# A change to a kernel

A Trainium2 kernel in raw Bass. Each change is traced through the code before it is run; then its result is given, and at the end why.

## The kernel

This version passes the check below. Parts that the changes do not touch are left out, as marked.

~~~python
from contextlib import ExitStack
import concourse.bass as bass
from concourse import mybir
F32 = mybir.dt.float32
F32R = mybir.dt.float32r
BF16 = mybir.dt.bfloat16
I32 = mybir.dt.int32
U32 = mybir.dt.uint32
ALU = mybir.AluOpType
ACT = mybir.ActivationFunctionType
AX = mybir.AxisListType
P = 128
PASSES = ((0, 0), (0, 1), (1, 0))
EPS = 1e-5
GROUP_TILES = 3
GROUP = GROUP_TILES * P
class Signal:
    def __init__(self, sem, per=1, batches=None):
        self.sem, self.per, self.batches = sem, per, batches
    def at(self, batch, k=None):
        j, off = batch
        if self.batches and isinstance(j, int) and 2 * j + off >= self.batches:
            j, off, k = 0, self.batches - 1, None
        value = 2 * self.per * j + (self.per * off + (self.per if k is None else k))
        return max(value, 0) if isinstance(value, int) else value
# ... lines 26 to 28 left out
    def of(self, batch):
        return self.sems[batch[1] % 2]
    def at(self, batch):
        value = 16 * self.per * batch[0] + 16 * self.per * (batch[1] // 2 + 1)
        return max(value, 0) if isinstance(value, int) else value
def back(batch, k):
    return (batch[0], batch[1] - k)
def audio_tower(nc, x, wq, wk, wv, wo, gate_w, w1, w2, w3, sw1, sw2, sw3, expert_bias, cos, sin, out):
    NB, C3, D = x.shape
    C = C3 // 3
    E, _, HID = w1.shape
    HD = 64
    NH = wq.shape[0] // HD
    NKV = wk.shape[0] // HD
    G = NH // NKV
    QKV = (NH + 2 * NKV) * HD
    QK = (NH + NKV) * HD
    KC = D // P
    HC = 4
    HW = HID // HC
    HG = HID + E
    TOKENS = NB * C
    CAP = -(-TOKENS // GROUP) * GROUP + GROUP
    ENTRY = 2
    NOWHERE = 1 << 22
    TILES = (2 * TOKENS - E) // P + E
    TRIPLES, PAIRS = (TILES - E) // 3, E
    NG = TRIPLES + PAIRS
# ... lines 57 to 59 left out
    LAG = 3
    VW = HD + 1
# ... lines 62 to 65 left out
    with ExitStack() as ctx:
        def sem(name):
            return ctx.enter_context(nc.semaphore(name))
        def sbuf(name, shape, dt=F32, where=ctx):
            return where.enter_context(nc.sbuf_tensor(name, shape, dt))
# ... lines 71 to 74 left out
        ps = ctx.enter_context(nc.psum_tensor("ps", [P, 8, 512], F32))
        ident = sbuf("ident", [P, P])
        base = sbuf("base", [P, E])
        T = GROUP_TILES
        early = sbuf("early", [P, 2 * KC * HID])
        weights_raw = sbuf("weights_raw", [P, KC, D])
        entries = [sbuf(f"entries{p}", [P, T, ENTRY]) for p in range(2)]
        rows = [sbuf(f"rows{i}", [P, D]) for i in range(T)]
        group_row = sbuf("group_row", [1, NG], I32)
        group_expert = sbuf("group_expert", [1, NG], I32)
        number = sbuf("number", [1, NG])
        expert_f = sbuf("expert_f", [1, NG])
        row_f = sbuf("row_f", [1, NG])
# ... lines 88 to 93 left out
        sums = [sbuf(f"sums{q}", [1, 2, 2 * E]) for q in range(2)]
        kinds = sbuf("kinds", [1, 2, E + 1])
        skip = sbuf("skip", [1, 2, E])
        THIRD = 16
        ONE_THIRD = float((1 << THIRD) // 3 + 1)
        assert TILES * ((1 << THIRD) // 3 + 1) < 1 << 24
        assert 2 * 3 * D + D == 2 * KC * HID
        raws = (early[:, 0:KC * HID].rearrange("p (k h) -> p k h", k=KC),
# ... lines 102 to 115 stand in the diff
        w2s = resident("w2s", [P, HC, D])
        TAIL = HID - 3 * P
# ... lines 118 to 120 left out
        bias_t = sbuf("bias_t", [P, E], F32, tower)
        iota8 = sbuf("iota8", [P, E], F32, tower)
        tri = sbuf("tri", [P, P], BF16, tower)
        ones16 = sbuf("ones16", [P, P], BF16, tower)
        mhalf = sbuf("mhalf", [P, 1], F32, tower)
        tokf = sbuf("tokf", [P, 1], F32, tower)
        X = [early[:, p * 3 * D:(p + 1) * 3 * D].rearrange("p (a d) -> p a d", a=3) for p in range(2)]
# ... lines 128 to 134 left out
        x_in = dma_signal("x_in")
        x_scaled, qk_hi, qk_lo = signal("x_scaled"), signal("qk_hi"), signal("qk_lo")
# ... lines 137 to 145 stand in the diff
            raw_q = sbuf("raw_q", [P, KC, D], F32, c0)
            raw_k = sbuf("raw_k", [P, D], F32, c0)
# ... lines 148 to 155 left out
            jobs += [(raw_o[:, j, :], woT, P * j, o_in, 16) for j in range(KC)]
            direct = [(raw_1, w1g, w1_in, 32), (raw_3, w3s, w3_in, 16), (raw_2, w2s, w2_in, 48)]
# ... lines 158 to 165 stand in the diff
                                     ).then_inc(q_in, 16)
                    sp.dma_start(raw_k[:, :], wk).then_inc(kv_in, 16)
                    sp.dma_start(raw_v[:, :], wv).then_inc(kv_in, 16)
                    sp.dma_start(raw_o[:, :, :], wo.rearrange("(j p) d -> p j d", p=P)).then_inc(o_in, 16)
                    sp.dma_start(raw_1[:, :, 0:HID], sw1.rearrange("(k p) h -> p k h", p=P)).then_inc(w1_in, 16)
# ... lines 171 to 210 left out
                def _(dve):
# ... lines 212 to 218 left out
                    nc.vector.memset(kinds[:], 0.0).then_inc(s_set, 1)
                    for i in range(T):
                        nc.vector.memset(rows[i][:], 0.0).then_inc(s_set, 1)
                    dve.wait_ge(s_const2, 2)
                    nc.vector.tensor_copy(tri[:], trif[:]).then_inc(s_set, 1)
# ... lines 224 to 230 stand in the diff
                        if n < 2:
                            nc.vector.tensor_tensor(w[1][:], raw[:], w[0][:].bitcast(F32), ALU.subtract).then_inc(s_lo, 1)
# ... lines 233 to 235 left out
                    nc.vector.tensor_tensor(w2s[1][0:TAIL, 3, :], raw_2[0:TAIL, 3, :],
                                            w2s[0][0:TAIL, 3, :].bitcast(F32), ALU.subtract).then_inc(s_lo, 1)
                @block.tensor
                def _(pe):
# ... lines 240 to 254 stand in the diff
                    nc.scalar.activation(qk_high[0][0:C, :, :], X[0][0:C, 0:2, :], ACT.Copy).then_inc(qk_hi.sem, 1)
# ... lines 256 to 262 stand in the diff
                        nc.scalar.activation(w[0][:], raw[:], ACT.Copy).then_inc(s_hi, 1)
        def pair(name, shape, dt=F32):
# ... lines 265 to 267 left out
        def parts(name, shape):
            return one(name + "_hi", shape, F32R), one(name + "_lo", shape, F32R)
# ... lines 270 to 275 left out
        h = pair("h", [P, D])
        st1, ag1 = one("st1", [P, 6]), one("ag1", [P, 2])
# ... lines 278 to 284 stand in the diff
        prob = one("prob", [P, NKV, G * C])
# ... lines 286 to 288 left out
        h2 = pair("h2", [P, D])
        y = pair("y", [P, D])
        yT = parts("yT", [P, KC, P])
        th = one("th", [P, HID])
        ga = one("ga", [P, HID])
        gb = one("gb", [P, HID])
        hT = parts("hT", [P, HC, P])
        h3 = pair("h3", [P, D])
        nl, ex, se, rse = one("nl", [P, 1]), one("ex", [P, E]), one("se", [P, 1]), one("rse", [P, 1])
        sc, met, v8, i8 = one("sc", [P, E]), one("met", [P, E]), one("v8", [P, E]), one("i8", [P, E], U32)
        i2 = one("i2", [P, 2])
        oh = one("oh", [P, 2, E])
        m16 = one("m16", [P, E], BF16)
        junk = one("junk", [P, E])
        posb = one("posb", [P, E])
        slotf = one("slotf", [P, 2])
        slot = pair("slot", [P, 2], I32)
        entry = [pair(f"entry{k}_", [P, ENTRY]) for k in range(2)]
        h3_out, y_out = (dma_signal(n) for n in ("h3_out", "y_out"))
        scattered = dma_signal("scattered", 2)
        wo_ps, xT_ps, vT_ps, eT_ps = signal("wo_ps"), signal("xT_ps"), signal("vT_ps"), signal("eT_ps", KC)
        q_ps, yT_ps, kv_ps = signal("q_ps"), signal("yT_ps"), signal("kv_ps")
        up_ps, qk_ps, rT_ps, hT_ps = signal("up_ps", 2), signal("qk_ps", KC), signal("rT_ps"), signal("hT_ps")
        s_ps, o_ps, pv_ps, aT_ps = signal("s_ps", 2), signal("o_ps"), signal("pv_ps", 2), signal("aT_ps")
        rank_ps, dn_ps = signal("rank_ps"), signal("dn_ps")
        xT_hi, vT_hi, yT_hi, v_sb, th_sb = (signal(n) for n in ("xT_hi", "vT_hi", "yT_hi", "v_sb", "th_sb"))
        ex_sb, e_sb, qkT_hi, hT_hi = signal("ex_sb"), signal("e_sb", KC), signal("qkT_hi"), signal("hT_hi")
# ... lines 316 to 321 left out
        rope_sb, nl_sb, ga_sb, gb_sb = signal("rope_sb", 3), signal("nl_sb"), signal("ga_sb"), signal("gb_sb")
        qkT_lo, hT_lo, pick, m16_sb = signal("qkT_lo"), signal("hT_lo"), signal("pick", 12), signal("m16_sb")
        rden_sb, attn_sb, rz_sb = signal("rden_sb", 2), signal("attn_sb", 2), signal("rz_sb")
        e_lo = signal("e_lo", KC)
        h3_sb, aT_lo, place = signal("h3_sb"), signal("aT_lo"), signal("place", 5)
# ... lines 327 to 329 left out
        def alone(eng):
            eng.sem_inc(past, 1)
# ... lines 332 to 349 left out
        RANKS = D - 2 * E
        CAPF = 50.0
        TANH = 1.0 / (16.0 * CAPF)
        with nc.Block() as block:
# ... lines 354 to 400 left out
            def _(pe):
# ... lines 402 to 406 left out
                def step(t, has, n):
# ... lines 408 to 426 left out
                    def turn_weights(j):
# ... lines 428 to 431 left out
                        for i in range(KC):
                            last = nc.tensor.transpose(ps[:, j % 2, i * P:(i + 1) * P], e[:, i, j * P:(j + 1) * P],
# ... lines 434 to 438 left out
                    def attend(kv):
                        pe.wait_ge(p_sb.sem, p_sb.at(f, kv + 1))
                        for j in range(G):
                            last = nc.tensor.matmul(ps[0:C, 7 - kv, j * VW:(j + 1) * VW],
# ... lines 443 to 448 stand in the diff
                    if has(3):
                        pe.wait_ge(tanh_sb.sem, tanh_sb.at(f))
                        product(pe, ps[0:C, 7, 0:HID], yT, w3s, P, 0, HID, yT_lo.sem, yT_lo.at(g)).then_inc(up_ps.sem, 1)
# ... lines 452 to 454 left out
                    if has(0):
                        pe.wait_ge(x_in.of(t), x_in.at(t))
                        pe.wait_ge(qkT_lo.sem, qkT_lo.at(f))
                        for k in range(KC):
                            last = nc.tensor.transpose(ps[:, 2, k * C:(k + 1) * C],
# ... lines 460 to 465 left out
                    if has(2):
                        pe.wait_ge(v_sb.sem, v_sb.at(f))
                        pe.wait_ge(gb_sb.sem, gb_sb.at(g))
                        attend(0)
                        pe.wait_ge(ga_sb.sem, ga_sb.at(g))
                        attend(1)
                    if has(1):
# ... lines 473 to 478 stand in the diff
                        for k in range(3):
                            nc.tensor.transpose(ps[:, 2, k * C:(k + 1) * C], gb[0:C, k * P:(k + 1) * P],
                                                ident[0:C, 0:C])
                        nc.tensor.transpose(ps[0:TAIL, 2, 3 * C:4 * C], gb[0:C, 3 * P:HID],
                                            ident[0:C, 0:C]).then_inc(hT_ps.sem, 1)
# ... lines 484 to 499 left out
                    if has(3):
# ... lines 501 to 505 left out
                        pe.wait_ge(hT_lo.sem, hT_lo.at(g))
                        for part in range(2):
                            down_part(3, part)
# ... lines 509 to 520 stand in the diff
                        pe.wait_ge(hT_lo.sem, hT_lo.at(g))
                        if has(0):
                            pe.wait_ge(vT_sb.sem, vT_sb.at(t))
                        for k in range(NH // 2 + 1):
                            last = nc.tensor.transpose(ps[:, 2 + k // 4, (k % 4) * C:(k % 4 + 1) * C],
# ... lines 526 to 561 left out
            def _(act):
# ... lines 563 to 573 left out
                def step(t, has, n):
# ... lines 575 to 648 left out
                    if has(1):
# ... lines 650 to 653 left out
                        nc.scalar.activation(qkT[0][:, 4, :], ps[:, 3, 0:C], ACT.Copy).then_inc(qkT_hi.sem, 1)
                    if has(2):
# ... lines 656 to 661 stand in the diff
                        act.wait_ge(o_ps.sem, o_ps.at(t))
                        act.wait_ge(h2_sb.sem, h2_sb.at(f))
                        nc.scalar.activation(h[p][0:C, :], ps[0:C, 0, :], ACT.Copy).then_inc(h_sb.sem, 1)
# ... lines 665 to 670 stand in the diff
                    return nc.vector.tensor_tensor(dst[1][:, :, 0:C], ps[:, bank, 0:KC * C].rearrange(
                        "p (k c) -> p k c", k=KC), dst[0][:, :, 0:C].bitcast(F32), ALU.subtract)
                def step(t, has, n):
# ... lines 674 to 679 stand in the diff
                            nc.vector.tensor_reduce(negmax[:, i:i + 1], ps[:, (i + 1) % 2, :], AX.X, ALU.max,
# ... lines 681 to 696 left out
                    def chosen(ins):
                        ins.then_inc(pick.sem, 1)
                        c[0] += 1
                        dve.wait_ge(pick.sem, pick.at(g, c[0]))
# ... lines 701 to 706 stand in the diff
                        dve.wait_ge(st1_sb.sem, st1_sb.at(a))
                        alone(dve)
# ... lines 709 to 716 left out
                    if has(1):
                        dve.wait_ge(rs1_sb.sem, rs1_sb.at(a))
# ... lines 719 to 742 stand in the diff
                    if has(0):
                        dve.wait_ge(e_sb.sem, e_sb.at(t))
                        dve.wait_ge(e_norm.sem, e_norm.at(a))
                        nc.vector.reciprocal(rz[:, :], total[:, :]).then_inc(rz_sb.sem, 1)
# ... lines 747 to 773 stand in the diff
                    if has(1):
# ... lines 775 to 802 left out
                    if has(2):
                        dve.wait_ge(rs2_sb.sem, rs2_sb.at(f))
                        dve.wait_ge(y_out.of(back(f, 2)), y_out.at(back(f, 2)))
                        nc.vector.tensor_scalar(y[pf][0:C, :], h2[pf][0:C, :], ag2[0:C, 0:1], rs2[0:C, :],
                                                ALU.subtract, ALU.mult).then_inc(y_sb.sem, 1)
                    if has(1):
                        dve.wait_ge(qkT_hi.sem, qkT_hi.at(a))
                        nc.vector.tensor_tensor(qkT[1][:, 0:4, :], ps[:, 2, 0:4 * C].rearrange("p (k c) -> p k c", k=4),
# ... lines 811 to 841 stand in the diff
                    ins.then_inc(tables, 1)
                    done[0] += 1
                    dve.wait_ge(tables, done[0])
                def whole_part(dst_i, dst, src, factor, shift):
                    if factor is not None:
                        then(nc.vector.tensor_scalar(dst, src, factor, None, ALU.mult))
                        src = dst
# ... lines 849 to 869 left out
                upto = running(1)
# ... lines 871 to 875 left out
                upto = running(2)
                then(nc.vector.tensor_scalar(skip[:, 0, :], triples, -float(GROUP), float(CAP), ALU.mult, ALU.add))
# ... lines 878 to 902 stand in the diff
                def rstd(b, aggr, ve, rs, aggr_sb, ve_done, rs_done, rs_used):
# ... lines 904 to 962 left out
        with ExitStack() as c2:
            def pair(name, shape, dt=F32):
                return [sbuf(f"{name}{p}", shape, dt, c2) for p in range(2)]
            FULL = 3
            BLOCKS = FULL + 1
            assert 2 * TAIL == P and T == 3
# ... lines 969 to 975 stand in the diff
            th, ga, vb = (sbuf(n, [P, GROUP], F32, c2) for n in ("eth", "ega", "evb"))
            gb = pair("egb", [P, GROUP])
            uT = [sbuf("uT_hi", [P, BLOCKS, GROUP], F32R, c2), sbuf("uT_lo", [P, FULL, GROUP], F32R, c2)]
            res = [sbuf(f"res{i}", [P, D], F32, c2) for i in range(T)]
            def tiles(name, per=1):
# ... lines 981 to 990 stand in the diff
                return 2 if isinstance(j, int) and off >= TRIPLES else T
# ... lines 992 to 1017 left out
            with nc.Block() as block:
                @block.sync
                def _(sp):
                    def at(table, group):
                        n = 2 * group[0] + group[1]
                        return table[0:1, n:n + 1] if isinstance(n, int) else table[0:1, bass.ds(n, 1)]
# ... lines 1024 to 1034 left out
                    def fetch_weights(group):
# ... lines 1036 to 1048 left out
                        sp.dma_start(raws[2][:, 0:FULL, :], second[:, 0:FULL * P, :].rearrange(
                            "o (k p) h -> p (o k) h", p=P)).then_inc(w_in[2].of(group), 16)
                        for side in range(2):
# ... lines 1052 to 1057 stand in the diff
                        if left:
                            fetch_weights(back(group, -1))
# ... lines 1060 to 1133 left out
                def _(act):
                    def split_up(group, n):
                        act.wait_ge(w_in[n].of(group), w_in[n].at(group))
                        act.wait_ge(u_ps.sem, u_ps.at(block_of(back(group, 2), FULL)))
                        nc.scalar.activation(W13[group[1] % 2][0][:, :, n * HID:(n + 1) * HID], raws[n][:],
                                             ACT.Copy).then_inc(w_hi[n].sem, 1)
# ... lines 1140 to 1143 left out
                    def scale_rows(group, i):
                        act.wait_ge(rows_in[i], landed(group))
                        nc.scalar.activation(rows[i][:], rows[i][:], ACT.Copy,
                                             scale=entries[group[1] % 2][:, i, 1:2]).then_inc(scaled.sem, 1)
# ... lines 1148 to 1151 left out
                    def tanh(group, c, n=P):
                        t = block_of(group, c)
                        act.wait_ge(u_ps.sem, u_ps.at(t, 1))
                        act.wait_ge(ga_sb.sem, ga_sb.at(back(t, 1)))
                        m = P * size(group)
                        nc.scalar.activation(th[0:n, 0:m], ps[0:n, 2 + 2 * (c % 2), 0:m], ACT.Tanh,
                                             scale=0.5).then_inc(th_sb.sem, 1)
                    def inner_hi(group, c, n=P):
# ... lines 1160 to 1169 stand in the diff
                        if left:
                            rows_hi(after, 1)
                            split_down(after)
                            if size(after) > 2:
                                rows_hi(after, 2)
# ... lines 1175 to 1187 stand in the diff
                                split_up(after, 0)
                            inner_hi(group, 0)
# ... lines 1190 to 1215 left out
                    each_group(act, work)
                @block.vector
# ... lines 1218 to 1223 stand in the diff
                        n = size(group)
                        nc.vector.tensor_copy(goal[group[1] % 2][:, 0:n],
                                              entries[group[1] % 2][:, 0:n, 0].bitcast(I32)).then_inc(goal_sb.sem, 1)
                    def split_up(group, n):
                        part = slice(n * HID, (n + 1) * HID)
                        w = W13[group[1] % 2]
                        dve.wait_ge(w_hi[n].sem, w_hi[n].at(group))
                        nc.vector.tensor_tensor(w[1][:, :, part], raws[n][:], w[0][:, :, part].bitcast(F32),
                                                ALU.subtract).then_inc(w_lo[n].sem, 1)
# ... lines 1233 to 1279 left out
                        nc.vector.tensor_copy(res[i][:], ps[:, RES_BANK[i], :]).then_inc(res_sb.sem, 1)
# ... lines 1281 to 1291 stand in the diff
                            gate(group, c)
                            if left and c < 2 and size(group) == 2:
# ... lines 1294 to 1300 stand in the diff
                            inner_lo(group, 2)
                        if left:
# ... lines 1303 to 1310 left out
                        if left and size(after) > 2:
# ... lines 1312 to 1317 stand in the diff
                @block.gpsimd
# ... lines 1319 to 1377 left out
        args.append(nc.dram_tensor(name, a.shape, _mybir.dt.from_np(a.dtype), kind="ExternalInput").ap())
# ... lines 1379 to 1382 left out
~~~

## The check

Each version is built for the chip and then run in the instruction-level simulator with its race detector on. The run must end, and the outputs must be finite and agree with the reference within bounds. A version can fail by a data race, a semaphore race, a deadlock, NaN or inf, wrong values, a read of memory that it has not written, or a refusal by the build. The simulator fills memory that was never written with NaN and refuses most reads of bytes that still belong to an earlier tile. The race detector takes semaphore waits and drains, with what follows from them, as order. Queue order serves between TensorE's matmuls and transposes, except in the row-tile case below; on another engine it does not order a compute instruction's write after an earlier compute instruction's read, whatever the distance. It also counts as data races, when nothing orders them, two engines on one PSUM bank and 32-partition quadrant, reads included; two matmuls from different row tiles of one tiling mode into one bank and quadrant; and two Pool instructions in which different Q7 cores both read or both write the same 16 partitions, the cores being counted from each operand's start partition. A wait on an engine's compute instruction covers its earlier compute instructions. Most reads of SBUF or PSUM bytes last written under another tensor's name are refused, padding included.

## Change 1, to the kernel above

~~~diff
--- before.py
+++ after.py
@@ -102,14 +102,21 @@
                 early[:, KC * HID:2 * KC * HID].rearrange("p (k h) -> p k h", k=KC), weights_raw[:, :, :])
         def pair_of(name, per=1):
             return DmaSignal(*(sem(f"{name}_{p}") for p in range(2)), per)
+        mixed = sbuf("mixed", [P, 2 * KC * 2 * HID], F32R)
+        assert 2 * KC * QKV + 2 * KC * P == 2 * KC * 2 * HID
+        first_up = [mixed[:, q * KC * 2 * HID:(q + 1) * KC * 2 * HID].rearrange("p (k h) -> p k h", k=KC) for q in range(2)]
         entries_in = pair_of("entries_in")
         rows_in = [sem(f"rows_in_{i}") for i in range(T)]
         w_in = [pair_of("w_in0"), pair_of("w_in1", 2), pair_of("w_in2", 3)]
-        tables = sem("tables")
+        tables, laid, tables_done = sem("tables"), sem("laid"), sem("tables_done")
+        scaled = Signal(sem("t_scaled"))
+        w_hi, w_lo = ([Signal(sem(f"{part}{n}")) for n in range(3)] for part in ("w_hi", "w_lo"))
         tower = ctx.enter_context(ExitStack())
         def resident(name, shape):
             return (sbuf(name + "_hi", shape, F32R, tower), sbuf(name + "_lo", shape, F32R, tower))
-        wqkv = resident("wqkv", [P, KC, QKV])
+        wqkv = [mixed[:, q * KC * QKV:(q + 1) * KC * QKV].rearrange("p (k h) -> p k h", k=KC) for q in range(2)]
+        xT = [mixed[:, 2 * KC * QKV + q * KC * P:2 * KC * QKV + (q + 1) * KC * P].rearrange("p (k c) -> p k c", k=KC)
+              for q in range(2)]
         woT = resident("woT", [P, KC, D])
         w1g = resident("w1g", [P, KC, HG])
         w3s = resident("w3s", [P, KC, HID])
@@ -137,9 +144,10 @@
         blanked = sem("blanked")
         QS = 1.0 / float(C) ** 0.25
         with ExitStack() as c0:
-            q_in, kv_in, o_in, w1_in, w3_in, w2_in, small_in = (
+            EVEN = C // 16 * 16
+            q_in, kv_in, o_in, w1_in, w3_in, w2_in, small_in, rest_in = (
                 c0.enter_context(nc.semaphore(n)) for n in
-                ("q_in", "kv_in", "o_in", "w1_in", "w3_in", "w2_in", "small_in"))
+                ("q_in", "kv_in", "o_in", "w1_in", "w3_in", "w2_in", "small_in", "rest_in"))
             s_const, s_const2, s_pe, s_hi, s_lo, s_set, s_empty = (
                 c0.enter_context(nc.semaphore(n)) for n in
                 ("s_const", "s_const2", "s_pe", "s_hi", "s_lo", "s_set", "s_empty"))
@@ -158,8 +166,9 @@
             with nc.Block() as block:
                 @block.sync
                 def _(sp):
-                    sp.dma_start(X[0][0:C, :, :],
-                                 x[0].rearrange("(a c) d -> c a d", a=3)).then_inc(x_in.of((0, 0)), 16)
+                    first = x[0].rearrange("(a c) d -> c a d", a=3)
+                    sp.dma_start(X[0][0:EVEN, :, :], first[0:EVEN, :, :]).then_inc(x_in.of((0, 0)), 16)
+                    sp.dma_start(X[0][EVEN:C, :, :], first[EVEN:C, :, :]).then_inc(rest_in, 16)
                     for g in range(NKV):
                         sp.dma_start(raw_q[g * HD:(g + 1) * HD, :, :],
                                      wq[g * G * HD:(g + 1) * G * HD, :].rearrange("(j p) d -> p j d", p=HD)
@@ -224,7 +233,7 @@
                     for n, (_, w, col, _, _) in enumerate(jobs):
                         dve.wait_ge(s_hi, n + 1)
                         nc.vector.tensor_tensor(w[1][:, :, col:col + P],
-                                                ps[:, n % 2, :].rearrange("p (k m) -> p k m", k=KC),
+                                                ps[:, n % 8, :].rearrange("p (k m) -> p k m", k=KC),
                                                 w[0][:, :, col:col + P].bitcast(F32), ALU.subtract).then_inc(s_lo, 1)
                     for n, (raw, w, _, _) in enumerate(direct):
                         dve.wait_ge(s_hi, len(jobs) + n + 1)
@@ -240,15 +249,16 @@
                     pe.wait_ge(s_const2, 2)
                     for n, (src, _, _, src_in, landed) in enumerate(jobs):
                         pe.wait_ge(src_in, landed)
-                        if n >= 2:
-                            pe.wait_ge(s_lo, n - 1)
+                        if n >= 8:
+                            pe.wait_ge(s_lo, n - 7)
                         for k in range(KC):
-                            last = nc.tensor.transpose(ps[:, n % 2, k * P:(k + 1) * P], src[:, k * P:(k + 1) * P],
+                            last = nc.tensor.transpose(ps[:, n % 8, k * P:(k + 1) * P], src[:, k * P:(k + 1) * P],
                                                        ident[:])
                         last.then_inc(s_pe, 1)
                 @block.scalar
                 def _(act):
                     act.wait_ge(x_in.of((0, 0)), x_in.at((0, 0)))
+                    act.wait_ge(rest_in, 16)
                     nc.scalar.activation(X[0][0:C, 0:2, :], X[0][0:C, 0:2, :], ACT.Copy,
                                          scale=QS).then_inc(x_scaled.sem, 1)
                     act.wait_ge(x_scaled.sem, x_scaled.at((0, 0)))
@@ -256,7 +266,7 @@
                     for n, (_, w, col, _, _) in enumerate(jobs):
                         act.wait_ge(s_pe, n + 1)
                         nc.scalar.activation(w[0][:, :, col:col + P],
-                                             ps[:, n % 2, :].rearrange("p (k m) -> p k m", k=KC),
+                                             ps[:, n % 8, :].rearrange("p (k m) -> p k m", k=KC),
                                              ACT.Copy).then_inc(s_hi, 1)
                     for raw, w, src_in, landed in direct:
                         act.wait_ge(src_in, landed)
@@ -278,7 +288,6 @@
         st2, ag2 = one("st2", [P, 6]), one("ag2", [P, 2])
         ve1, rs1 = one("ve1", [P, 1]), one("rs1", [P, 1])
         ve2, rs2 = one("ve2", [P, 1]), one("rs2", [P, 1])
-        xT = parts("xT", [P, KC, P])
         rc = one("rc", [P, QK])
         rsn = one("rsn", [P, QK])
         qkT = parts("qkT", [P, NH // 2 + 1, C])
@@ -443,6 +452,14 @@
                                                     prob[0:C, kv, j * C:(j + 1) * C], vaug[0:C, kv, :],
                                                     start=True, stop=True)
                         last.then_inc(pv_ps.sem, 1)
+                    def rank():
+                        pe.wait_ge(m16_sb.sem, m16_sb.at(g))
+                        pe.wait_ge(aT_lo.sem, aT_lo.at(f))
+                        nc.tensor.matmul(ps[0:C, 3, RANKS:RANKS + E], tri[0:C, 0:C], m16[0:C, :],
+                                         start=True, stop=True)
+                        nc.tensor.matmul(ps[:, 3, RANKS + E:RANKS + 2 * E], ones16[0:C, :], m16[0:C, :],
+                                         start=True, stop=True).then_inc(rank_ps.sem, 1)
+                    end = n == NB + LAG - 1
                     if has(0):
                         scores(0)
                         scores(1)
@@ -473,6 +490,8 @@
                         pe.wait_ge(yT_lo.sem, yT_lo.at(g))
                         pe.wait_ge(xT_hi.sem, xT_hi.at(a))
                         product(pe, ps[0:C, 4, :], xT, wqkv, P, 0, D, xT_lo.sem, xT_lo.at(a)).then_inc(q_ps.sem, 1)
+                    if end:
+                        rank()
                     if has(3):
                         pe.wait_ge(gb_sb.sem, gb_sb.at(g))
                         pe.wait_ge(vT_sb.sem, vT_sb.at(t))
@@ -509,12 +528,8 @@
                         for k in range(3):
                             last = down_part(k, 0, c=1, last=(k == 2))
                         last.then_inc(dn_ps.sem, 1)
-                        pe.wait_ge(m16_sb.sem, m16_sb.at(g))
-                        pe.wait_ge(aT_lo.sem, aT_lo.at(f))
-                        nc.tensor.matmul(ps[0:C, 3, RANKS:RANKS + E], tri[0:C, 0:C], m16[0:C, :],
-                                         start=True, stop=True)
-                        nc.tensor.matmul(ps[:, 3, RANKS + E:RANKS + 2 * E], ones16[0:C, :], m16[0:C, :],
-                                         start=True, stop=True).then_inc(rank_ps.sem, 1)
+                        if not end:
+                            rank()
                     if has(1):
                         pe.wait_ge(rope_add.sem, rope_add.at(a))
                         pe.wait_ge(aT_lo.sem, aT_lo.at(f))
@@ -656,6 +671,12 @@
                         act.wait_ge(yT_ps.sem, yT_ps.at(f))
                         act.wait_ge(up_ps.sem, up_ps.at(g))
                         hi_part(yT, 4).then_inc(yT_hi.sem, 1)
+                        if n == NB + LAG - 2:
+                            act.wait_ge(kv_ps.sem, kv_ps.at((0, NB - 1)))
+                            for u in range(2):
+                                act.wait_ge(w_in[u].of((0, 0)), w_in[u].at((0, 0)))
+                                nc.scalar.activation(first_up[0][:, :, u * HID:(u + 1) * HID], raws[u],
+                                                     ACT.Copy).then_inc(w_hi[u].sem, 1)
                     if has(1):
                         soften(0)
                     if has(0):
@@ -665,6 +686,10 @@
                     if has(1):
                         soften(1)
                 each_step(act, step)
+                for i in range(T):
+                    act.wait_ge(rows_in[i], 16)
+                    nc.scalar.activation(rows[i][:], rows[i][:], ACT.Copy,
+                                         scale=entries[0][:, i, 1:2]).then_inc(scaled.sem, 1)
             @block.vector
             def _(dve):
                 def lo_part(dst, bank):
@@ -674,6 +699,7 @@
                     a, f, g = back(t, 1), back(t, 2), back(t, 3)
                     pa, pf, pg = a[1] % 2, f[1] % 2, g[1] % 2
                     c = [0]
+                    end = n == NB + LAG - 1
                     def maxima(k):
                         for i in (2 * k, 2 * k + 1):
                             dve.wait_ge(qk_ps.sem, qk_ps.at(t, i + 1))
@@ -701,6 +727,62 @@
                     def placed(ins, k):
                         ins.then_inc(place.sem, 1)
                         dve.wait_ge(place.sem, place.at(g, k))
+                    def gated():
+                        dve.wait_ge(ex_sb.sem, ex_sb.at(g))
+                        nc.vector.scalar_tensor_tensor(ga[0:C, :], th[0:C, :], 1.0, ps[0:C, 6, 0:HID],
+                                                       ALU.add, ALU.mult).then_inc(ga_sb.sem, 1)
+                        dve.wait_ge(ga_sb.sem, ga_sb.at(g))
+                        dve.wait_ge(up_ps.sem, up_ps.at(g))
+                        dve.wait_ge(hT_ps.sem, hT_ps.at(back(g, 1)))
+                        nc.vector.scalar_tensor_tensor(gb[0:C, :], ga[0:C, :], 0.5, ps[0:C, 7, 0:HID],
+                                                       ALU.mult, ALU.mult).then_inc(gb_sb.sem, 1)
+                    def scored():
+                        dve.wait_ge(place.sem, place.at(back(g, 1)))
+                        chosen(nc.vector.reciprocal(rse[0:C, :], se[0:C, :]))
+                        chosen(nc.vector.tensor_scalar(sc[0:C, :], ex[0:C, :], rse[0:C, :], None, ALU.mult))
+                        chosen(nc.vector.tensor_tensor(met[0:C, :], sc[0:C, :], bias_t[0:C, :], ALU.add))
+                        alone(dve)
+                        chosen(nc.vector.max(v8[0:C, :], met[0:C, :]))
+                    def picked():
+                        alone(dve)
+                        chosen(nc.vector.max_index(i8[0:C, :], v8[0:C, :], met[0:C, :]))
+                        chosen(nc.vector.tensor_copy(i2[0:C, :], i8[0:C, 0:2]))
+                        for k in range(2):
+                            chosen(nc.vector.tensor_scalar(oh[0:C, k, :], iota8[0:C, :], i2[0:C, k:k + 1], None,
+                                                           ALU.is_equal))
+                        dve.wait_ge(rank_ps.sem, rank_ps.at(back(g, 1)))
+                        nc.vector.tensor_tensor(m16[0:C, :], oh[0:C, 0, :], oh[0:C, 1, :],
+                                                ALU.add).then_inc(m16_sb.sem, 1)
+                    def inner():
+                        dve.wait_ge(hT_hi.sem, hT_hi.at(g))
+                        nc.vector.tensor_tensor(hT[1][:, 0:3, 0:C],
+                                                ps[:, 2, 0:3 * C].rearrange("p (k c) -> p k c", k=3),
+                                                hT[0][:, 0:3, 0:C].bitcast(F32), ALU.subtract)
+                        nc.vector.tensor_tensor(hT[0][TAIL:P, 3, 0:C], ps[0:TAIL, 2, 3 * C:4 * C],
+                                                hT[0][0:TAIL, 3, 0:C].bitcast(F32),
+                                                ALU.subtract).then_inc(hT_lo.sem, 1)
+                    def summed():
+                        dve.wait_ge(dn_ps.sem, dn_ps.at(g))
+                        dve.wait_ge(h3_out.of(back(g, 2)), h3_out.at(back(g, 2)))
+                        nc.vector.tensor_tensor(h3[pg][0:C, :], ps[0:C, 6, :], h2[pg][0:C, :],
+                                                ALU.add).then_inc(h3_sb.sem, 1)
+                    def entered():
+                        dve.wait_ge(scattered.of(back(g, 2)), scattered.at(back(g, 2)))
+                        for k in range(2):
+                            chosen(nc.vector.scalar_tensor_tensor(junk[0:C, :], sc[0:C, :], 1.0, oh[0:C, k, :],
+                                                                  ALU.mult, ALU.mult, accum_out=entry[k][pg][0:C, 1:2]))
+                        chosen(nc.vector.tensor_scalar(tokf[:], tokf[:], float(C), None, ALU.add))
+                        for k in range(2):
+                            last = nc.vector.tensor_copy(entry[k][pg][0:C, 0:1].bitcast(I32), tokf[0:C, :])
+                        chosen(last)
+                    def ranked():
+                        dve.wait_ge(rank_ps.sem, rank_ps.at(g))
+                        placed(nc.vector.tensor_tensor(posb[0:C, :], ps[0:C, 3, RANKS:RANKS + E], base[0:C, :], ALU.add), 1)
+                        placed(nc.vector.tensor_tensor(base[:, :], ps[:, 3, RANKS + E:RANKS + 2 * E], base[:, :], ALU.add), 2)
+                        for k in range(2):
+                            placed(nc.vector.scalar_tensor_tensor(junk[0:C, :], posb[0:C, :], 1.0, oh[0:C, k, :],
+                                                                  ALU.mult, ALU.mult, accum_out=slotf[0:C, k:k + 1]), 3 + k)
+                        placed(nc.vector.tensor_copy(slot[pg][0:C, :], slotf[0:C, :]), 5)
                     if has(1):
                         dve.wait_ge(h_sb.sem, h_sb.at(a))
                         nc.vector.bn_stats(st1[0:C, :], h[pa][0:C, :]).then_inc(st1_sb.sem, 1)
@@ -719,24 +801,12 @@
                         dve.wait_ge(xT_ps.sem, xT_ps.at(f))
                         nc.vector.tensor_scalar(xn[0:C, :], h[pa][0:C, :], ag1[0:C, 0:1], rs1[0:C, :],
                                                 ALU.subtract, ALU.mult).then_inc(xn_sb.sem, 1)
-                    if has(3):
-                        dve.wait_ge(ex_sb.sem, ex_sb.at(g))
-                        nc.vector.scalar_tensor_tensor(ga[0:C, :], th[0:C, :], 1.0, ps[0:C, 6, 0:HID],
-                                                       ALU.add, ALU.mult).then_inc(ga_sb.sem, 1)
-                        dve.wait_ge(ga_sb.sem, ga_sb.at(g))
-                        dve.wait_ge(up_ps.sem, up_ps.at(g))
-                        dve.wait_ge(hT_ps.sem, hT_ps.at(back(g, 1)))
-                        nc.vector.scalar_tensor_tensor(gb[0:C, :], ga[0:C, :], 0.5, ps[0:C, 7, 0:HID],
-                                                       ALU.mult, ALU.mult).then_inc(gb_sb.sem, 1)
+                    if has(3) and not end:
+                        gated()
                     if has(0):
                         maxima(1)
-                    if has(3):
-                        dve.wait_ge(place.sem, place.at(back(g, 1)))
-                        chosen(nc.vector.reciprocal(rse[0:C, :], se[0:C, :]))
-                        chosen(nc.vector.tensor_scalar(sc[0:C, :], ex[0:C, :], rse[0:C, :], None, ALU.mult))
-                        chosen(nc.vector.tensor_tensor(met[0:C, :], sc[0:C, :], bias_t[0:C, :], ALU.add))
-                        alone(dve)
-                        chosen(nc.vector.max(v8[0:C, :], met[0:C, :]))
+                    if has(3) and not end:
+                        scored()
                     if has(1):
                         dve.wait_ge(xT_hi.sem, xT_hi.at(a))
                         lo_part(xT, 3).then_inc(xT_lo.sem, 1)
@@ -747,27 +817,13 @@
                     if has(2):
                         normalise(0)
                         normalise(1)
-                    if has(3):
-                        alone(dve)
-                        chosen(nc.vector.max_index(i8[0:C, :], v8[0:C, :], met[0:C, :]))
-                        chosen(nc.vector.tensor_copy(i2[0:C, :], i8[0:C, 0:2]))
-                        for k in range(2):
-                            chosen(nc.vector.tensor_scalar(oh[0:C, k, :], iota8[0:C, :], i2[0:C, k:k + 1], None,
-                                                           ALU.is_equal))
-                        dve.wait_ge(rank_ps.sem, rank_ps.at(back(g, 1)))
-                        nc.vector.tensor_tensor(m16[0:C, :], oh[0:C, 0, :], oh[0:C, 1, :],
-                                                ALU.add).then_inc(m16_sb.sem, 1)
+                    if has(3) and not end:
+                        picked()
                     if has(2):
                         dve.wait_ge(aT_hi.sem, aT_hi.at(f))
                         lo_part(aT, 3).then_inc(aT_lo.sem, 1)
-                    if has(3):
-                        dve.wait_ge(hT_hi.sem, hT_hi.at(g))
-                        nc.vector.tensor_tensor(hT[1][:, 0:3, 0:C],
-                                                ps[:, 2, 0:3 * C].rearrange("p (k c) -> p k c", k=3),
-                                                hT[0][:, 0:3, 0:C].bitcast(F32), ALU.subtract)
-                        nc.vector.tensor_tensor(hT[0][TAIL:P, 3, 0:C], ps[0:TAIL, 2, 3 * C:4 * C],
-                                                hT[0][0:TAIL, 3, 0:C].bitcast(F32),
-                                                ALU.subtract).then_inc(hT_lo.sem, 1)
+                    if has(3) and not end:
+                        inner()
                     if has(0):
                         weights_lo(0)
                         weights_lo(1)
@@ -811,31 +867,30 @@
                                                 qkT[0][:, 0:4, :].bitcast(F32), ALU.subtract)
                         nc.vector.tensor_tensor(qkT[1][:, 4, :], ps[:, 3, 0:C], qkT[0][:, 4, :].bitcast(F32),
                                                 ALU.subtract).then_inc(qkT_lo.sem, 1)
-                    if has(3):
-                        dve.wait_ge(dn_ps.sem, dn_ps.at(g))
-                        dve.wait_ge(h3_out.of(back(g, 2)), h3_out.at(back(g, 2)))
-                        nc.vector.tensor_tensor(h3[pg][0:C, :], ps[0:C, 6, :], h2[pg][0:C, :],
-                                                ALU.add).then_inc(h3_sb.sem, 1)
-                    if has(3):
-                        dve.wait_ge(scattered.of(back(g, 2)), scattered.at(back(g, 2)))
-                        for k in range(2):
-                            chosen(nc.vector.scalar_tensor_tensor(junk[0:C, :], sc[0:C, :], 1.0, oh[0:C, k, :],
-                                                                  ALU.mult, ALU.mult, accum_out=entry[k][pg][0:C, 1:2]))
-                        chosen(nc.vector.tensor_scalar(tokf[:], tokf[:], float(C), None, ALU.add))
-                        for k in range(2):
-                            last = nc.vector.tensor_copy(entry[k][pg][0:C, 0:1].bitcast(I32), tokf[0:C, :])
-                        chosen(last)
+                    if has(3) and not end:
+                        summed()
+                    if has(3) and not end:
+                        entered()
                     if has(2):
                         dve.wait_ge(yT_hi.sem, yT_hi.at(f))
                         lo_part(yT, 4).then_inc(yT_lo.sem, 1)
-                    if has(3):
-                        dve.wait_ge(rank_ps.sem, rank_ps.at(g))
-                        placed(nc.vector.tensor_tensor(posb[0:C, :], ps[0:C, 3, RANKS:RANKS + E], base[0:C, :], ALU.add), 1)
-                        placed(nc.vector.tensor_tensor(base[:, :], ps[:, 3, RANKS + E:RANKS + 2 * E], base[:, :], ALU.add), 2)
-                        for k in range(2):
-                            placed(nc.vector.scalar_tensor_tensor(junk[0:C, :], posb[0:C, :], 1.0, oh[0:C, k, :],
-                                                                  ALU.mult, ALU.mult, accum_out=slotf[0:C, k:k + 1]), 3 + k)
-                        placed(nc.vector.tensor_copy(slot[pg][0:C, :], slotf[0:C, :]), 5)
+                        if n == NB + LAG - 2:
+                            for u in range(2):
+                                dve.wait_ge(w_hi[u].sem, 1)
+                                part = slice(u * HID, (u + 1) * HID)
+                                nc.vector.tensor_tensor(first_up[1][:, :, part], raws[u], first_up[0][:, :, part].bitcast(F32),
+                                                        ALU.subtract).then_inc(w_lo[u].sem, 1)
+                    if has(3) and not end:
+                        ranked()
+                    if end:
+                        dve.wait_ge(ex_sb.sem, ex_sb.at(g))
+                        scored()
+                        picked()
+                        entered()
+                        ranked()
+                        gated()
+                        inner()
+                        summed()
                 each_step(dve, step)
                 done = [0]
                 def then(ins):
@@ -878,25 +933,6 @@
                 then(nc.vector.tensor_tensor(skip[:, 1, :], kinds[:, 0, 1:E + 1], triples, ALU.subtract))
                 then(nc.vector.tensor_scalar(skip[:, 1, :], skip[:, 1, :], float(GROUP), float(CAP), ALU.mult, ALU.add))
                 then(nc.vector.scalar_tensor_tensor(skip[:, 1, :], pairs, -float(2 * P), skip[:, 1, :], ALU.mult, ALU.add))
-                for kind, (n0, n1, rows_) in enumerate(((0, TRIPLES, GROUP), (TRIPLES, NG, 2 * P))):
-                    many = n1 - n0
-                    passed = prob[0:1, :, :].rearrange("p a b -> p (a b)")[:, 0:E * many]
-                    by_expert = passed.rearrange("p (e n) -> p e n", e=E)
-                    by_group = passed.rearrange("p (e n) -> p n e", e=E)
-                    then(nc.vector.tensor_tensor(by_expert, number[:, None, n0:n1].to_broadcast([1, E, many]),
-                                                 upto[:, kind, E:2 * E, None].to_broadcast([1, E, many]), ALU.is_ge))
-                    then(nc.vector.tensor_reduce(expert_f[:, n0:n1], by_group, AX.X, ALU.add))
-                    then(nc.vector.tensor_tensor(by_expert, by_expert,
-                                                 skip[:, kind, :, None].to_broadcast([1, E, many]), ALU.mult))
-                    then(nc.vector.tensor_reduce(row_f[:, n0:n1], by_group, AX.X, ALU.add))
-                    then(nc.vector.scalar_tensor_tensor(row_f[:, n0:n1], number[:, n0:n1], float(rows_), row_f[:, n0:n1],
-                                                        ALU.mult, ALU.add))
-                then(nc.vector.scalar_tensor_tensor(row_f[:, TRIPLES:NG], kinds[:, 0, 0:1].to_broadcast([1, PAIRS]),
-                                                    float(GROUP), row_f[:, TRIPLES:NG], ALU.mult, ALU.add))
-                then(nc.vector.tensor_scalar(expert_f[:], expert_f[:], float(E - 1), None, ALU.min))
-                then(nc.vector.tensor_scalar(row_f[:], row_f[:], float(E * CAP), None, ALU.min))
-                then(nc.vector.tensor_copy(group_expert[:], expert_f[:]))
-                then(nc.vector.tensor_copy(group_row[:], row_f[:]))
             @block.gpsimd
             def _(pool):
                 last_entry = pool.to_reg(REGIONS - 1)
@@ -969,7 +1005,8 @@
             TURN_BANK = (0, 1, 5)
             RES_BANK = (6, 7, 4)
             HALF = HID + TAIL
-            W13 = [[sbuf(f"up_{part}{p}", [P, KC, 2 * HID], F32R, c2) for part in ("hi", "lo")] for p in range(2)]
+            W13 = [first_up, [sbuf(f"up_{part}", [P, KC, 2 * HID], F32R, c2) for part in ("hi", "lo")]]
+            passed_t = sbuf("passed", [1, E * TRIPLES], F32, c2)
             W2 = [[sbuf(f"down_{part}{p}", [P, BLOCKS, D], F32R, c2) for part in ("hi", "lo")] for p in range(2)]
             goal = pair("goal", [P, T], I32)
             rT = [sbuf(f"rT_{part}", [P, KC, GROUP], F32R, c2) for part in ("hi", "lo")]
@@ -981,10 +1018,9 @@
                 return Signal(c2.enter_context(nc.semaphore(name)), per)
             added = tiles("added", 16)
             rT_ps, u_ps, d_ps = tiles("t_rT_ps"), tiles("t_u_ps", 2), tiles("t_d_ps")
-            scaled, rT_hi, th_sb, vb_sb, uT_hi = (tiles("t_" + n) for n in ("scaled", "rT_hi", "th_sb", "vb_sb", "uT_hi"))
+            rT_hi, th_sb, vb_sb, uT_hi = (tiles("t_" + n) for n in ("rT_hi", "th_sb", "vb_sb", "uT_hi"))
             goal_sb = tiles("goal_sb")
             rT_lo, ga_sb, gb_sb, uT_lo, res_sb = (tiles("t_" + n) for n in ("rT_lo", "ga_sb", "gb_sb", "uT_lo", "res_sb"))
-            w_hi, w_lo = [tiles(f"w_hi{n}") for n in range(3)], [tiles(f"w_lo{n}") for n in range(3)]
             cleared = c2.enter_context(nc.semaphore("cleared"))
             def size(group):
                 j, off = group
@@ -1052,6 +1088,7 @@
                             sp.dma_start(raws[2][side * TAIL:(side + 1) * TAIL, FULL, :],
                                          second[:, FULL * P:HID, :].rearrange("o p h -> (o p) h")).then_inc(
                                              w_in[2].of(group), 16)
+                    sp.wait_ge(tables_done, 1)
                     def work(group, first, left):
                         if first:
                             fetch_entries(back(group, -1))
@@ -1160,10 +1197,13 @@
                         act.wait_ge(gb_sb.sem, gb_sb.at(block_of(group, c)))
                         m = P * size(group)
                         nc.scalar.activation(uT[0][0:n, c, 0:m], gb[c % 2][0:n, 0:m], ACT.Copy).then_inc(uT_hi.sem, 1)
-                    def small_end(group, after, left):
+                    def small_end(group, after, left, first=False):
                         tanh(group, 3, TAIL)
                         act.wait_ge(gb_sb.sem, gb_sb.at(back(block_of(group, FULL), BLOCKS)))
                         nc.scalar.activation(vb[0:TAIL, 0:P * size(group)], ps[TAIL:P, 4, 0:P * size(group)], ACT.Copy).then_inc(vb_sb.sem, 1)
+                        if first:
+                            for i in range(size(after)):
+                                scale_rows(after, i)
                         if left:
                             rows_hi(after, 0)
                         inner_hi(group, 3, TAIL)
@@ -1175,13 +1215,19 @@
                     def work(group, first, left):
                         after = back(group, -1)
                         if first:
-                            split_up(group, 0)
-                            split_up(group, 1)
-                            for i in range(size(group)):
-                                scale_rows(group, i)
                             for i in range(size(group)):
                                 rows_hi(group, i)
                             split_down(group)
+                        if first:
+                            for c in range(2):
+                                tanh(group, c)
+                                inner_hi(group, c)
+                            tanh(group, 2)
+                            inner_hi(group, 2)
+                            split_up(after, 0)
+                            small_end(group, after, left, True)
+                            split_up(after, 1)
+                            return
                         if size(group) == 2:
                             tanh(group, 0)
                             if left:
@@ -1218,6 +1264,31 @@
                 def _(dve):
                     for p in range(2):
                         nc.vector.memset(W2[p][1][TAIL:P, FULL, :].bitcast(F32), 0.0).then_inc(cleared, 1)
+                    def second_half():
+                        done = [0]
+                        def then(ins):
+                            ins.then_inc(laid, 1)
+                            done[0] += 1
+                            dve.wait_ge(laid, done[0])
+                        for kind, (n0, n1, rows_) in enumerate(((0, TRIPLES, GROUP), (TRIPLES, NG, 2 * P))):
+                            many = n1 - n0
+                            passed = passed_t[:, 0:E * many]
+                            by_expert = passed.rearrange("p (e n) -> p e n", e=E)
+                            by_group = passed.rearrange("p (e n) -> p n e", e=E)
+                            then(nc.vector.tensor_tensor(by_expert, number[:, None, n0:n1].to_broadcast([1, E, many]),
+                                                         sums[1][:, kind, E:2 * E, None].to_broadcast([1, E, many]), ALU.is_ge))
+                            then(nc.vector.tensor_reduce(expert_f[:, n0:n1], by_group, AX.X, ALU.add))
+                            then(nc.vector.tensor_tensor(by_expert, by_expert,
+                                                         skip[:, kind, :, None].to_broadcast([1, E, many]), ALU.mult))
+                            then(nc.vector.tensor_reduce(row_f[:, n0:n1], by_group, AX.X, ALU.add))
+                            then(nc.vector.scalar_tensor_tensor(row_f[:, n0:n1], number[:, n0:n1], float(rows_), row_f[:, n0:n1],
+                                                                ALU.mult, ALU.add))
+                        then(nc.vector.scalar_tensor_tensor(row_f[:, TRIPLES:NG], kinds[:, 0, 0:1].to_broadcast([1, PAIRS]),
+                                                            float(GROUP), row_f[:, TRIPLES:NG], ALU.mult, ALU.add))
+                        then(nc.vector.tensor_scalar(expert_f[:], expert_f[:], float(E - 1), None, ALU.min))
+                        then(nc.vector.tensor_scalar(row_f[:], row_f[:], float(E * CAP), None, ALU.min))
+                        then(nc.vector.tensor_copy(group_expert[:], expert_f[:]))
+                        nc.vector.tensor_copy(group_row[:], row_f[:]).then_inc(tables_done, 1)
                     def goals(group):
                         dve.wait_ge(entries_in.of(group), entries_in.at(group))
                         dve.wait_ge(added.sem, added.at(last_of(back(group, 2))))
@@ -1281,11 +1352,10 @@
                     def work(group, first, left):
                         after = back(group, -1)
                         if first:
-                            goals(group)
-                            split_up(group, 0)
-                            split_up(group, 1)
                             for i in range(size(group)):
                                 rows_lo(group, i)
+                            goals(group)
+                            second_half()
                         if size(back(group, 1)) > 2:
                             split_down(group)
                         for c in range(FULL):
@@ -1294,7 +1364,9 @@
                                 split_up(after, c)
                             if c < 2 or size(group) > 2:
                                 inner_lo(group, c)
-                            if left and c < 2 and size(group) > 2:
+                            if first and c == 2:
+                                split_up(after, 0)
+                            if left and c < 2 and size(group) > 2 and not first:
                                 split_up(after, c)
                         gate(group, 3)
                         if size(group) == 2:
@@ -1312,6 +1384,8 @@
                             rows_lo(after, 2)
                         if size(group) > 2:
                             result(group, 2)
+                        if first:
+                            split_up(after, 1)
                         if left:
                             goals(after)
                     each_group(dve, work)
~~~

### Trace

1. Hunks, in order.
- `mixed` (F32R, outer scope) now holds `wqkv`, `xT` and `first_up`. `laid`, `tables_done`, `scaled`, `w_hi`, `w_lo` move to or appear in the outer scope.
- `X[0]` loads in two DMAs (`x_in`, `rest_in`).
- Setup jobs rotate over eight banks instead of two.
- PE: `rank()` is a helper, called earlier in the last step.
- ACT: step NB+LAG-2 splits `raws[0..1]` into `first_up[0]`; after the steps it scales `rows`.
- DVE: gate and routing code becomes helpers, reordered in the last step; `first_up[1]` is written in step NB+LAG-2.
- The table tail moves from the tower to `second_half` in the expert block, in `passed_t`; SP waits `tables_done`.
- Expert block: ACT and DVE get a path for the first group.

2. Sizes of `mixed`. TAIL=64 follows from `2 * TAIL == P`, so HID=448; `2 * 3 * D + D == 2 * KC * HID` agrees with D=512, KC=4 (3584). The new assert then needs 8*QKV + 1024 = 7168, so QKV=768. Columns: wqkv hi 0:3072, lo 3072:6144, xT hi 6144:6656, lo 6656:7168; first_up[0] 0:3584, first_up[1] 3584:7168. The bytes are 28672, exactly what `wqkv` (24576) and `xT` (4096) took in the tower and what `W13[0]` took in the expert scope. Growth is 4096 B in setup, whose `raw_*` buffers are released before the step tensors, plus one small `passed_t`. No full total can be formed.

3. Can `first_up` overwrite live weights? ACT writes after `kv_ps.at((0, NB - 1))` = NB with per=1. Step n=NB+1 (LAG=3) has f=NB-1, and batch NB-1 made its q and kv products in step NB. The printed q product precedes the unprinted kv one by the order of the source as far as it shows; a wait on `kv_ps` covers earlier PE instructions. `xT` was read by the same products. DVE's write of first_up[1] waits `w_hi[u].sem, 1`, which follows ACT's `kv_ps` wait, so PE's reads of wqkv lo and xT are behind it. DVE's own earlier read of xT hi is ordered through `xT_lo`, PE, `kv_ps`, ACT and `w_hi`. All these bytes carry the single tensor name `mixed`, so the rename rule is not touched.

4. Does the `w_in` wait in step NB+1 get its data? `raws[0]` and `raws[1]` lie in `early`, over both X buffers, and X's last use for input is around step NB-1. The loads for group (0,0) are in lines left out. The expert block's SP fetches `back(group, -1)`, the next group, so group 0 is fetched elsewhere; `w_in` and `early` have outer scope, which fits a fetch inside the tower. If that fetch were issued only after SP's stores of the last batch, ACT would wait for ever. The printed lines do not show its place; this remains a risk, not a finding. The same holds for `rows_in[i], 16` after ACT's steps: the gather must be issued in the tower's Pool stream. `rows`, `entries` and `rows_in` being in the outer scope points that way.

5. X in two DMAs. ACT waits `x_in` and then `rest_in, 16` before it reads rows 0:C. Each DMA has its own semaphore, so no count is mixed. Later readers stand after ACT's wait. The second DMA is empty only if C is a multiple of 16; C is not printed.

6. Eight setup banks. At n=8 PE reuses bank 0 and waits `s_lo` ≥ 1, job 0's subtraction, which itself follows ACT's copy via `s_hi`. n=9 waits 2. DVE and ACT read job n's bank in turn through `s_pe`, `s_hi`. No two engines share a bank at once, and the printed setup lines use no other PSUM.

7. Last step, n=NB+2. PE: the up product into bank 7 after `tanh_sb`; then `rank()` waits `m16_sb`; then `gb_sb` for the transposes into bank 2. DVE: `ex_sb`, `scored`, `picked` (m16), `entered`, `ranked` (waits `rank_ps`), `gated` (waits `up_ps`), `inner`, `summed`. Is there a cycle? m16 needs only `ex_sb` and the previous rank; rank needs m16; gb needs up, already issued; hT_ps needs gb; `inner` needs ACT's hT_hi; down needs hT_lo; `summed` needs dn_ps. Every edge points forward.

8. Counts there. `pick` has per=12: scored 4, picked 4 (max_index, i2, two one-hots), entered 2+1+1=4, in the old relative order. `place` runs 1 to 5. `aT_lo.at(f)` in `rank` names a batch past the end; `Signal.at` clamps it when `batches` is set, and the old code used the same value in that step. Bank 3 has no other user in a step with only `has(3)`; DVE reads it after `rank_ps`. Bank 6 is rewritten by down only after hT_hi, which follows gb, hence ga's read.

9. Does a write race an old read through the reorder? `gb` waits `hT_ps.at(back(g, 1))`; `m16` waits the previous rank; `entry` waits `scattered`. `ga` and `hT` are written later than before, behind the same chains. These close.

10. `second_half`. It reads `number`, `kinds`, `skip`, `sums[1]`, all outer scope. Is `sums[1]` the value once called `upto`? `running` is left out; doubling shifts 1, 2, 4 over E=8 make three hops, ending at the opposite buffer from the start, consistent with `sums[1]` if the start is `sums[0]`. `passed_t` is written by `is_ge` before any read and each step waits on `laid`. The pair pass needs E*8 columns, so TRIPLES ≥ 8; TOKENS is not printed. The last copy raises `tables_done`, after `group_expert` was waited on. SP waits for it before its work.

11. First group cycle. DVE: rows_lo, goals, tables, split_down, gates. ACT: rows_hi, split_down, then tanh and inner_hi for c=0..2, `split_up(after, 0)`, `small_end`. SP's next fetch needs tables and the first group's `w_lo`, already raised in the tower. DVE's `split_up(after, 0)` after c=2 meets ACT's; gate(3) needs tanh 3, which ACT issues next without waiting on DVE's subtraction. ACT's `scale_rows(after, i)` needs rows gathered after group 0's transposes, available before.

12. `split_up(after, 1)` is last on both engines, after `result(group, 2)`. If PE began group 1's up product before group 0's last down, a cycle would arise; RES_BANK's 4 is also an up bank (`2 + 2 * (c % 2)`), which favours downs first. PE's lines are left out.

13. Operands. Copies of F32 to F32R and F32 subtractions with bitcast are of the old kind, SBUF on ACT and DVE; the free sizes are plain three-dimensional views. `w_hi`/`w_lo` count 1 for group (0,0), as `at` expects, and group 1 gives 2. `scaled` gets three for group 0, as before.

14. Forecast: no fault appears in the printed lines. The riskiest new access is the write of `first_up` over `wqkv` and `xT`, closed by `act.wait_ge(kv_ps.sem, kv_ps.at((0, NB - 1)))` and DVE's `w_hi` wait. The remaining doubt is a hang over the unprinted fetch place in the tower or PE order in the first group. A pass is expected.

Verdict before the run: it passes the check (chance of passing: 72 in 100).

### Result

The version passed the check. It also gave the right result on a Trainium2 chip.

## Why change 1 passed

A near version failed with a data race:

~~~text
RaceCondition: Single-core race (core 0)
WRITE(se) without proper synchronization with prior op READ(se) which is DVE instruction #6790, but this WRITE is only synchronized with DVE instructions through #6789.
Prior Instruction I-4782 : DVE Reciprocal wait:S[place]>=635 out=[dt.float32@rse_set:[[1, 125], [1, 1]]] in=[dt.float32@se_set:[[1, 125], [1, 1]]]  update:S[pick]++1
Current Instruction I-3455 : ACT Activation wait:S[pick]>=1524 out=[dt.float32@ex_set:[[8, 125], [1, 8]], dt.float32@se_set:[[1, 125], [1, 1]]] in=[dt.float32@ps_set+3520:[[4096, 125], [1, 8]], dt.float32@nl_set:[[1, 125], [1, 1]], 1, 0] func=ActivationFunctionType.Exp  update:S[ex_sb]++1
~~~

From that version to this one:

~~~diff
--- before.py
+++ after.py
@@ -884,4 +884,5 @@
                         ranked()
                     if end:
+                        dve.wait_ge(ex_sb.sem, ex_sb.at(g))
                         scored()
                         picked()
~~~

The easiest place to break is the reordered last step. `scored()` opens with a reciprocal of `se`, yet its own first wait is only `place`. In the kernel before the change, the gate code with `dve.wait_ge(ex_sb.sem, ex_sb.at(g))` stood ahead of it. Other steps still call `gated()` first, so they keep that wait. The `if end:` branch moves `gated()` behind `ranked()`, so it needs the wait repeated before `scored()`, and this version has it.

The near version lacks that one line. Its message shows a Reciprocal waiting `place>=635` (5 × 127) and the Exp waiting `pick>=1524` (12 × 127). Both therefore belong to batch index 127, the reader running with no wait on its own producer. The detector words it as ACT's WRITE of `se` unordered with DVE's earlier READ: the Exp is ordered only through #6789, and the read is #6790. With the added line the read follows `ex_sb`, so this pair has an order.

The rule comes from the message and the stated check; the skill's account of independent engines agrees. Stale `se` and `ex` on a chip without the line is likely, not run.

The trace in hindsight. Step 7 decided it: it lists `ex_sb` ahead of `scored`, but tests only for a cycle and never says that this wait orders the reciprocal after the Exp. Step 9, on reordering, omits `se` and `ex`; step 14 names another access as riskiest.

False, step 7: "m16 needs only `ex_sb` and the previous rank"; `scored` also waits `place.at(back(g, 1))`. The no-cycle finding stands. False, step 12: `split_up(after, 1)` is not last on both engines, because on DVE `goals(after)` follows it under `if left:`. Too wide, step 11: "already raised in the tower" holds for `w_lo[0]` and `w_lo[1]` only, since the tower's loop is `for u in range(2)` and `split_down(group)` still runs in the expert block.

Steps 4, 10, 11 and 12 rested on left-out lines (the fetch place, `running`, SP's and PE's orders). The pass settles their hang and value doubts for the simulator, and the separate chip run gave the right result. The message shows C=125, so `EVEN` is 112 and 13 rows remain, closing step 5's doubt.

To carry over. When blocks on one engine are reordered for a special last step, list for each moved block the inputs that another engine writes, and check that a wait on that producer still precedes the first read instead of staying in a block now called later.
